# A change to a kernel

A Trainium2 kernel in raw Bass. Each change is traced through the code before it is run; then its result is given, and at the end why.

## The inputs

From the reference program:

~~~python
kernel_name = 'mk_early_fusion_embed_d1_tok_img512_r4_c27e4c'
~~~

The reference program's inputs, by name, type and shape:

~~~text
x: float32 [64, 3, 224, 224]
x_txt: int32 [64, 77]
L0_tok_W: float32 [128, 2352]
L0_tok_b: float32 [128]
L0_tok_class_token: float32 [1, 128]
L0_tok_pos_embed: float32 [65, 128]
L0_txt_p: float32 [1]
L0_attn_Wl: float32 [16, 128, 128]
L0_attn_bl: float32 [16, 128]
L0_attn_Wq: float32 [16, 128, 32]
L0_attn_Wk: float32 [16, 128, 32]
L0_attn_Wv: float32 [16, 128, 32]
L0_attn_Wo: float32 [128, 512]
L0_attn_bo: float32 [128]
L0_ffn_gate_w: float32 [16, 128]
L0_ffn_re_w1: float32 [16, 128, 512]
L0_ffn_re_b1: float32 [16, 512]
L0_ffn_re_w2: float32 [16, 512, 128]
L0_ffn_re_b2: float32 [16, 128]
L0_ffn_se_w1: float32 [2, 128, 512]
L0_ffn_se_b1: float32 [2, 512]
L0_ffn_se_w2: float32 [2, 512, 128]
L0_ffn_se_b2: float32 [2, 128]
~~~

## The kernel

This version passes the check below. Parts that the changes do not touch are left out, as marked.

~~~python
import concourse.bass as bass
from concourse import mybir
from contextlib import ExitStack
F32 = mybir.dt.float32
BF16 = mybir.dt.bfloat16
I32 = mybir.dt.int32
U32 = mybir.dt.uint32
ALU = mybir.AluOpType
ACT = mybir.ActivationFunctionType
AX = mybir.AxisListType
IMAGES, CHANNELS, SIDE = 64, 3, 224
GRID, PATCH = 8, 28
D = 128
PATCHES = GRID * GRID
TEXT = 77
SEQ = 1 + PATCHES + TEXT
TOKENS = IMAGES * SEQ
ROWS = CHANNELS * PATCH
END_TOKEN = 2
HEADS, HD = 16, 32
QUADS, QH = 4, 4
MAIN = 128
TAIL = SEQ - MAIN
# ... lines 24 to 35 left out
SLOTS = FILL_TILES * 128
ASSIGNED = PADDED * TOPK
ROW = D + 1
MASKED = -1e30
LN_EPS = 1e-5
TREE_LEVELS = 6
def build(nc, x, x_txt, tok_W, tok_b, tok_cls, tok_pos, txt_p, Wl, bl, Wq, Wk, Wv, Wo, bo,
          gate_w, re_w1, re_b1, re_w2, re_b2, se_w1, se_b1, se_w2, se_b2, out):
    ctx = ExitStack()
    with ctx:
        def sb(name, shape, dt=F32):
            return ctx.enter_context(nc.sbuf_tensor(name, shape, dt))
        def sem(name):
            return ctx.enter_context(nc.semaphore(name))
        bank = [ctx.enter_context(nc.psum_tensor(f"bank{i}", [128, 512], F32)) for i in range(8)]
        hT = sb("hT", [D, PADDED])
# ... lines 52 to 58 stand in the diff
        centre = sb("centre", [128, 128])
        mean_of = sb("mean_of", [128, 128])
        eps_col = sb("eps_col", [128, 1])
        posT = sb("posT", [D, 1 + PATCHES])
        patch_b = sb("patch_b", [D, 1])
        poly = sb("poly", [D, 1])
        qkv_w = sb("qkv_w", [D, 3, HEADS, HD])
        qkv_b = sb("qkv_b", [128, 3 * QUADS])
        woT = sb("woT", [128, QUADS, D])
        out_b = sb("out_b", [D, 1])
        head_rows = sb("head_rows", [128, QH])
        gate_wT = sb("gate_wT", [D, EXPERTS])
        b1T = sb("b1T", [128, ALL_EXPERTS * FB])
        b2_rows = sb("b2_rows", [ALL_EXPERTS, D])
        work = sb("work", [128, 9600])
        CHUNK_IMAGES = 4
        XT = CHUNK_IMAGES * GRID * SIDE
        x_tile = [region[0:ROWS, u * XT:(u + 1) * XT] for u in range(2)]
        o = 2 * XT
        wl_sb = region[:, o:o + HEADS * D].rearrange("p (h i) -> p h i", h=HEADS)
        o += HEADS * D
        wqkv_sb = region[:, o:o + HEADS * 3 * HD].rearrange("p (h c d) -> p h c d", h=HEADS, c=3)
        o += HEADS * 3 * HD
        wo_sb = region[:, o:o + HEADS * HD]
        assert o + HEADS * HD <= W_ELEMS
# ... lines 84 to 89 stand in the diff
        fold_ev = sem("fold_ev")
        passed = sem("passed")
        def settle(eng):
            eng.sem_inc(passed, 1)
        w_raw = hT[:, 0:CHANNELS * PATCH * PATCH]
        small = hT[:, 2400:2400 + 1024]
        pos_raw = small[0:1 + PATCHES, 0:128]
        cls_raw = small[0:1, 128:256]
        bl_raw = small[0:HEADS, 256:384]
        gate_raw = small[0:EXPERTS, 384:512]
# ... lines 100 to 102 left out
        bo_col = sb("bo_col", [D, 1])
        p_row = sb("p_row", [1, 1])
        poly_row = sb("poly_row", [1, D])
        posc = sb("posc", [D, 2])
# ... lines 107 to 124 left out
            sp.dma_start(b2_rows[0:EXPERTS, :], re_b2).then_inc(ffnb_in, 16)
            sp.dma_start(b2_rows[EXPERTS:ALL_EXPERTS, :], se_b2).then_inc(ffnb_in, 16)
        def setup_pool(pool):
            nc.gpsimd.memset(ident[:, :], 0.0).then_inc(pool_const, 1)
            pool.wait_ge(pool_const, 1)
            nc.gpsimd.affine_select(out=ident[:, :], in_=ident[:, :], compare_op=ALU.not_equal, fill=1.0,
                                    base=0, pattern=[[-1, 128]], channel_multiplier=1).then_inc(pool_const, 1)
            nc.gpsimd.memset(mean_of[:, :], 1.0 / D).then_inc(pool_const, 1)
            nc.gpsimd.memset(eps_col[:, :], LN_EPS).then_inc(pool_const, 1)
            pool.wait_ge(pool_const, 4)
# ... lines 135 to 140 stand in the diff
            pe.wait_ge(pool_const, POOL_CONST)
            pe.wait_ge(patchw_in, 64)
            wv = w_raw.rearrange("p (r c) -> p c r", c=PATCH)
            for j in range(W_BANKS):
                for k in range(4):
                    last = nc.tensor.transpose(bank[j][0:ROWS, k * 128:(k + 1) * 128], wv[:, 4 * j + k, :], ident[:, :])
                last.then_inc(setup_mm, 1)
            pe.wait_ge(dve_const, SETUP_ROWS)
            nc.tensor.transpose(bank[7][:, 0:65], pos_raw, ident[0:65, 0:65])
            nc.tensor.transpose(bank[7][:, 65:66], clsT_src, ident[0:1, 0:1])
            nc.tensor.transpose(bank[7][:, 66:67], poly_row[:, :], ident[0:1, 0:1])
            pe.wait_ge(attnw_in, 112)
            nc.tensor.transpose(bank[7][:, 68:84], bl_raw, ident[0:HEADS, 0:HEADS])
# ... lines 154 to 157 left out
            for j in range(QUADS):
                for k in range(QH):
                    last = nc.tensor.matmul(bank[j][:, k * 96:(k + 1) * 96], wl_sb[:, 4 * j + k, :],
                                            wqkv_sb[:, 4 * j + k, :, :], start=True, stop=True)
                last.then_inc(fold_mm, 1)
            for k in range(QUADS):
                last = nc.tensor.transpose(bank[4][:, k * 128:(k + 1) * 128], wo_sb[:, k * 128:(k + 1) * 128], ident[:, :])
            last.then_inc(fold_mm, 1)
            pe.wait_ge(setup_ev, W_BANKS + 1)
            for c in range(3):
                for h in range(HEADS):
                    q = 32 * (h % QH)
                    last = nc.tensor.matmul(bank[5][q:q + 32, c * QUADS + h // QH:c * QUADS + h // QH + 1],
                                            wqkv_sb[:, h, c, :], blT[:, h:h + 1], start=True, stop=True)
            last.then_inc(fold_mm, 1)
            pe.wait_ge(fold_ev, QUADS + 2)
            for k in range(QUADS):
                last = nc.tensor.matmul(bank[6][:, 0:1], woT[:, k, :], qkv_b[:, 2 * QUADS + k:2 * QUADS + k + 1],
                                        start=(k == 0), stop=(k == QUADS - 1))
            last.then_inc(fold_mm, 1)
        SETUP_ROWS = 16
        def setup_dve_rows(dve):
# ... lines 180 to 183 left out
            while n < D:
# ... lines 185 to 189 left out
                                        ALU.mult).then_inc(dve_const, 1)
                n, done = 2 * n, done + 1
            dve.wait_ge(patchw_in, 64)
            nc.vector.tensor_tensor(clsT_src, cls_raw, pos_raw[0:1, :], ALU.mult).then_inc(dve_const, 1)
            nc.vector.memset(head_rows[:, :], 0.0).then_inc(dve_const, 1)
            dve.wait_ge(dve_const, done + 2)
            for h in range(QH):
                nc.vector.memset(head_rows[32 * h:32 * h + 32, h:h + 1], 1.0).then_inc(dve_const, 1)
            nc.vector.memset(xT[:, TOKENS:], 0.0).then_inc(dve_const, 1)
            nc.vector.memset(hT[:, TOKENS:], 0.0).then_inc(dve_const, 1)
# ... lines 200 to 208 stand in the diff
            nc.vector.tensor_copy(posT[:, :], bank[7][:, 0:65]).then_inc(setup_ev, 1)
            nc.vector.tensor_copy(posc[:, :], bank[7][:, 65:67]).then_inc(setup_ev, 1)
            nc.vector.tensor_copy(gate_wT[:, :], bank[7][:, 84:100]).then_inc(setup_ev, 1)
            nc.vector.tensor_copy(b1T[:, :], bank[7][:, 100:172]).then_inc(setup_ev, 1)
            for j in range(QUADS):
                dve.wait_ge(fold_mm, j + 1)
                nc.vector.tensor_copy(qkv_w[:, :, QH * j:QH * j + QH, :],
                                      bank[j][:, 0:QH * 96].rearrange("p (h c d) -> p c h d", h=QH, c=3)).then_inc(fold_ev, 1)
            dve.wait_ge(fold_mm, QUADS + 1)
            nc.vector.tensor_copy(woT[:, :, :], bank[4][:, :].rearrange("p (k d) -> p k d", k=QUADS)).then_inc(fold_ev, 1)
            dve.wait_ge(fold_mm, QUADS + 2)
            nc.vector.tensor_copy(qkv_b[:, :], bank[5][:, 0:3 * QUADS]).then_inc(fold_ev, 1)
            dve.wait_ge(fold_mm, QUADS + 3)
# ... lines 222 to 225 left out
        wk = [0]
        def carve(n, parts=128):
            a = work[0:parts, wk[0]:wk[0] + n]
            wk[0] += n
            return a
# ... lines 231 to 246 left out
        seq_t = [carve(HALF * SW // 2, TEXT).bitcast(BF16).rearrange("p (b c) -> p b c", c=SW) for _ in range(2)]
        par_t = [carve(HALF * 78 // 2, TEXT).bitcast(BF16).rearrange("p (b c) -> p b c", c=78) for _ in range(2)]
        tree_bc = xT[0:TEXT, 0:IMAGES * TEXT].bitcast(BF16).rearrange("p (k b t) -> p k b t", k=2, t=TEXT)
# ... lines 250 to 260 left out
        def tree_rows_dve(dve):
# ... lines 262 to 289 left out
            assert n[0] == TREE_ROW, n[0]
        TREE_ROW = 21
        def tree_sp(sp):
# ... lines 293 to 295 left out
            for k in range(2):
                src = tree_dram[k:k + 1, :, :].rearrange("k b t -> k (b t)").to_broadcast([TEXT, IMAGES * TEXT])
                sp.dma_start(xT[0:TEXT, 0:IMAGES * TEXT].bitcast(BF16)[:, k * IMAGES * TEXT:(k + 1) * IMAGES * TEXT],
                             src).then_inc(tree_in, 16)
        def tree_pe(pe):
# ... lines 301 to 307 left out
            with pe.Fori(0, TURNS_1) as i:
                patch_piece(pe, i, 0)
                for lv in range(TREE_LEVELS):
                    w = 2 << lv
                    lo, hi = (0, TEXT + w) if lv < TREE_LEVELS - 1 else (TEXT, TEXT + w)
                    for u in range(2):
# ... lines 314 to 319 left out
                        for b in range(HALF):
                            last = nc.tensor.matmul(bank[2 * u][0:TEXT, b * (hi - lo):(b + 1) * (hi - lo)],
                                                    par_t[u][:, b, 0:TEXT], seq_t[u][:, b, lo:hi], start=True, stop=True)
# ... lines 323 to 329 left out
                for u in range(2):
                    pe.wait_ge(tree_ev[u], i * 11 + 11)
                    for b in range(HALF):
                        last = nc.tensor.matmul(bank[2 * u + 1][:, b * TEXT:(b + 1) * TEXT], seq_t[u][:, b, TEXT:TEXT + D],
                                                identb[0:TEXT, 0:TEXT], start=True, stop=True)
                    last.then_inc(tree_mm[u], 1)
        hT_img = hT[:, 0:TOKENS].rearrange("p (b s) -> p b s", s=SEQ)
        def tree_dve(dve):
            for u in range(2):
                dve.sem_inc(tree_h[u], 1)
            dve.wait_ge(tree_colmm, 1)
            nc.vector.tensor_copy(tree_cols, bank[0][0:TEXT, 0:4 * IMAGES].rearrange("p (k b) -> p k b", k=4)).then_inc(tree_col, 1)
            dve.wait_ge(tree_col, 1)
            nc.vector.tensor_copy(lr_cols, tree_cols[:, 2:4, :].rearrange("p k b -> p b k")).then_inc(tree_col, 1)
            dve.wait_ge(tree_col, 2)
            dve.wait_ge(tree_in, 32)
# ... lines 346 to 352 stand in the diff
                for u in range(2):
                    b0 = i * (2 * HALF) + u * HALF
                    nc.vector.tensor_tensor(par_t[u][:, :, 0:TEXT], tree_bc[:, 0, bass.ds(b0, HALF), :],
                                            tree_cols[:, 1, bass.ds(b0, HALF)].unsqueeze(2).to_broadcast([TEXT, HALF, TEXT]),
                                            ALU.is_equal).then_inc(tree_start[u], 1)
                    nc.vector.tensor_tensor(seq_t[u][:, :, 0:TEXT], tree_bc[:, 1, bass.ds(b0, HALF), :],
                                            tree_cols[:, 0, bass.ds(b0, HALF)].unsqueeze(2).to_broadcast([TEXT, HALF, TEXT]),
                                            ALU.is_equal).then_inc(tree_start[u], 1)
                    nc.vector.tensor_copy(seq_t[u][:, :, TEXT:TEXT + 2], lr_cols[:, bass.ds(b0, HALF), :]).then_inc(tree_start[u], 1)
                for lv in range(TREE_LEVELS):
# ... lines 363 to 379 left out
                if more:
                    spread_x(nc.vector, dve, i, PIECES + 2)
                patch_out(dve, i, 1)
                for u in range(2):
                    dve.wait_ge(tree_mm[u], i * 7 + 7)
                    nc.vector.tensor_scalar(hT_img[:, bass.ds(i * (2 * HALF) + u * HALF, HALF), 1 + PATCHES:SEQ],
                                            bank[2 * u + 1][:, 0:HALF * TEXT].rearrange("p (b t) -> p b t", b=HALF),
                                            posc[:, 1:2], None, ALU.mult).then_inc(tree_h[u], 1)
            with dve.Fori(0, TURNS_1 - 1) as i:
# ... lines 389 to 395 stand in the diff
                for lv in range(TREE_LEVELS - 1):
                    for u in range(2):
                        act.wait_ge(tree_mm[u], i * 7 + lv + 1)
                        nc.scalar.copy(par_t[u][:, :, 0:TEXT],
                                       bank[2 * u + 1][0:TEXT, 0:HALF * TEXT].rearrange("p (b t) -> p b t", b=HALF)).then_inc(tree_pw[u], 1)
                    if lv in (1, 3):
                        spread_x(nc.scalar, act, i, 4 + lv)
                if more:
                    spread_x(nc.scalar, act, i, PIECES + 1)
                    spread_x(nc.scalar, act, i, PIECES + 3)
            with act.Fori(0, TURNS_1 - 1) as i:
                turn(i, True)
            turn(TURNS_1 - 1, False)
        CHUNKS = IMAGES // CHUNK_IMAGES
        assert CHUNKS // 2 == TURNS_1
        CP = CHUNK_IMAGES * PATCHES
        x_in = [sem(f"x_in{u}") for u in range(2)]
        patch_ev = [sem(f"patch_ev{u}") for u in range(2)]
        x_v = x.rearrange("b c (g r) w -> b c r g w", r=PATCH)
# ... lines 415 to 424 stand in the diff
            u, k = divmod(n * KP, PATCH)
            turn = i + p // PIECES
            eng.wait_ge(x_in[u], (turn + 1) * (16 * CHANNELS * CHUNK_IMAGES))
# ... lines 428 to 436 stand in the diff
                    sp.dma_start(x_tile[u][c * PATCH:(c + 1) * PATCH, b * GRID * SIDE:(b + 1) * GRID * SIDE],
                                 x_v[bass.ds(b0 + b, 1), c, :, :, :]).then_inc(x_in[u], 16)
        def patch_first_sp(sp):
            for u in range(2):
                load_x(sp, u, u * CHUNK_IMAGES)
        def patch_sp(sp):
            with sp.Fori(1, CHUNKS // 2) as i:
                for u in range(2):
                    sp.wait_ge(xk_dve, i * 4 + (2 * u - 2))
                    sp.wait_ge(xk_act, i * 4 + (2 * u - 2))
                    load_x(sp, u, i * (2 * CHUNK_IMAGES) + u * CHUNK_IMAGES)
        def patch_piece(pe, i, n):
            u, k0 = divmod(n * KP, PATCH)
            if n % 2 == 0:
                pe.wait_ge(xk_dve, i * (PIECES // 2) + (n // 2 + 1))
            else:
                pe.wait_ge(xk_act, i * (PIECES // 2) + (n // 2 + 1))
# ... lines 454 to 456 left out
            for k in range(KP):
                ins = nc.tensor.matmul(bank[4 + u][:, 0:CP], patch_wT[:, k0 + k, :], x_k[n % RING][:, k, :],
                                       start=(k0 + k == 0), stop=(k0 + k == PATCH - 1))
            ins.then_inc(piece_mm, 1)
        def patch_dve(dve):
            dve.sem_inc(piece_mm, RING)
            dve.sem_inc(patch_ev[0], 1)
            dve.sem_inc(patch_ev[1], 1)
            nc.vector.tensor_copy(hT_img[:, :, 0:1].rearrange("p b s -> p (b s)"),
                                  posc[:, 0:1].to_broadcast([D, IMAGES])).then_inc(cls_done, 1)
        def patch_out(dve, i, u):
            dve.wait_ge(piece_mm, i * PIECES + (RING + (u + 1) * (PIECES // 2)))
            nc.vector.scalar_tensor_tensor(
                hT_img[:, bass.ds(i * (2 * CHUNK_IMAGES) + u * CHUNK_IMAGES, CHUNK_IMAGES), 1:1 + PATCHES],
                bank[4 + u][:, 0:CP].rearrange("p (b t) -> p b t", b=CHUNK_IMAGES), patch_b[:, :],
                posT[:, 1:1 + PATCHES].unsqueeze(1).to_broadcast([D, CHUNK_IMAGES, PATCHES]),
                ALU.add, ALU.mult).then_inc(patch_ev[u], 1)
        cls_done = sem("cls_done")
        slot_rows = nc.dram_tensor("slot_rows", (SLOTS + 128 * TOPK, ROW), F32, kind="Internal").ap()
        FT = FILL_TILES // FILLS
        fill = region[:, 0:FT * ROW].rearrange("p (j c) -> p j c", c=ROW)
        fill_ready, fill_out = sem("fill_ready"), sem("fill_out")
        SPARE = 128 * FT
        def fill_pool(pool):
            pool.wait_ge(piece_mm, RING + PIECES * TURNS_1)
            nc.gpsimd.memset(fill, 0.0).then_inc(fill_ready, 1)
            pool.wait_ge(fill_ready, 1)
            nc.gpsimd.iota(fill.bitcast(I32)[:, :, D], pattern=[[1, FT]], base=ASSIGNED,
                           channel_multiplier=FT).then_inc(fill_ready, 1)
        def fill_sp(sp):
            sp.wait_ge(fill_ready, 2)
            rows = slot_rows[0:SLOTS, :].rearrange("(f p j) c -> f p j c", p=128, j=FT)
            for f in range(FILLS):
                sp.dma_start(rows[f, :, :, :], fill).then_inc(fill_out, 16)
            sp.wait_ge(fill_out, 16 * FILLS)
        LW = 2 * SEQ
# ... lines 493 to 495 left out
        class Norm:
            def __init__(self, turns_before):
# ... lines 498 to 500 left out
                self.cx, self.sq, self.sdev, self.rstd = (
                    [work[:, (NU * k + u) * LW:(NU * k + u + 1) * LW] for u in range(NU)] for k in range(4))
# ... lines 503 to 513 left out
            def act(self, act):
                if not self.before:
                    for u in range(NU):
                        act.sem_inc(self.copied[u], 1)
                        act.sem_inc(self.sd[u], 1)
                with act.Fori(0, LCHUNKS // NU) as i:
                    for u in range(NU):
                        act.wait_ge(self.centred[u], i + (self.before + 1))
                        act.wait_ge(self.done[u], i + (self.before + 1))
                        nc.scalar.copy(self.cx[u], bank[u][:, 0:LW]).then_inc(self.copied[u], 1)
# ... lines 524 to 531 left out
            def dve(self, dve):
                if not self.before:
                    for u in range(NU):
                        dve.sem_inc(self.done[u], 1)
                def scale(i, u):
                    dve.wait_ge(self.rs[u], i + (self.before + 1))
                    nc.vector.tensor_tensor(xT[:, bass.ds(i * (NU * LW) + u * LW, LW)], self.cx[u], self.rstd[u],
                                            ALU.mult).then_inc(self.done[u], 1)
                with dve.Fori(0, LCHUNKS // NU) as i:
                    for u in range(NU):
                        dve.wait_ge(self.sd[u], i + (self.before + 2))
                        nc.vector.reciprocal(self.rstd[u], self.sdev[u]).then_inc(self.rs[u], 1)
                        if u:
                            scale(i, u - 1)
                    scale(i, NU - 1)
        norm1 = Norm(0)
        norm2 = Norm(LCHUNKS // NU)
        wk[0] = 0
# ... lines 550 to 556 stand in the diff
        probs = [carve(QH * MAIN) for _ in range(2)]
        probsT = [carve(QH * MAIN) for _ in range(2)]
        catT = carve(QUADS * SEQ).rearrange("p (g s) -> p g s", g=QUADS)
        TR = QH * TAIL
        nmax_t = carve(QUADS, TR)
        rsum_t = carve(QUADS, TR)
# ... lines 563 to 569 stand in the diff
              for u in range(2)]
        QT_AT = QZ_AT + 2 * HEADS * MAIN
        qz_t = [region[:, QT_AT + u * HEADS * TAIL:QT_AT + (u + 1) * HEADS * TAIL].rearrange("p (g h s) -> p g h s", g=QUADS, h=QH)
                for u in range(2)]
# ... lines 574 to 579 stand in the diff
            "s_mm", "max_done", "exp_done", "t_mm", "t_ev", "f_mm", "norm_done"))
        st_mm, maxt_done, expt_done, normt_done, tt_mm, tt_ev, tf_mm, tf_ev = (sem(n) for n in (
            "st_mm", "maxt_done", "expt_done", "normt_done", "tt_mm", "tt_ev", "tf_mm", "tf_ev"))
        ft_ev, o_mm, resid = sem("ft_ev"), sem("o_mm"), sem("resid")
# ... lines 584 to 589 stand in the diff
            pool.wait_ge(mask_ready, 2)
            nc.gpsimd.affine_select(out=mask_main[:, :, :], in_=mask_main[:, :, :], compare_op=ALU.is_ge, fill=MASKED,
                                    base=0, pattern=[[0, QH], [-1, MAIN]], channel_multiplier=1).then_inc(mask_ready, 1)
            pool.wait_ge(mask_ready, 3)
            for h in range(QH):
                for k in range(2):
                    pool.dma_start(mask_tail[h * TAIL:(h + 1) * TAIL, k, MAIN:SEQ],
                                   mask_main[0:TAIL, 0, 0:TAIL]).then_inc(mask_dma, 16)
        MASK_DMA = 16 * 2 * QH
        def qk_fill(pe, u, j, b):
            for k in range(3 * j, min(3 * j + 3, 8)):
                c, g = divmod(k, QUADS)
                last = nc.tensor.matmul(b[:, (k - 3 * j) * SEQ:(k - 3 * j + 1) * SEQ],
                                        qkv_w[:, c, QH * g:QH * g + QH, :], xs[u], start=True, stop=True)
            last.then_inc(qk_mm, 1)
        def v_fill(pe, u, part, b):
            lo, n = ((0, MAIN), (MAIN, TAIL))[part]
            nc.tensor.matmul(b[0:n, :], xs[u][:, lo:lo + n], qkv_w[:, 2, :, :], start=True, stop=True).then_inc(v_mm, 1)
        def s_fill(pe, u, g):
            nc.tensor.matmul(bank[g % 2][:, :], identb[:, :], mask_main[:, :, :], start=True, stop=False)
            for h in range(QH):
                last = nc.tensor.matmul(bank[g % 2][:, h * MAIN:(h + 1) * MAIN], qz[u][:, g, h, 0:MAIN],
                                        qk[u][:, QUADS + g, 0:MAIN], start=False, stop=(h == QH - 1))
            last.then_inc(s_mm, 1)
        def attn_pe(pe):
# ... lines 615 to 628 left out
            with pe.Fori(0, IMAGES // 2) as i:
                for u in range(2):
                    w = 1 - u
                    def st_fill(p):
                        settle(pe)
                        nc.tensor.matmul(bank[7][0:TR, 0:2 * SEQ], identb[0:TR, 0:TR], mask_tail[:, :, :], start=True, stop=False)
                        for k in range(2):
                            last = nc.tensor.matmul(bank[7][0:TR, k * SEQ:(k + 1) * SEQ], qz_t[u][:, 2 * p + k, :, :],
                                                    qk[u][:, QUADS + 2 * p + k, :], start=False, stop=(k == 1))
                        last.then_inc(st_mm, 1)
                    def t_fill(g):
                        pe.wait_ge(norm_done, at(i, u, 4, g + 1))
                        pe.wait_ge(t_ev, at(i, u, 4, g - 2 + 4 + 1))
                        for h in range(QH):
                            last = nc.tensor.transpose(bank[2 + g % 2][:, h * MAIN:(h + 1) * MAIN],
                                                       probs[g % 2][:, h * MAIN:(h + 1) * MAIN], ident[:, :])
                        last.then_inc(t_mm, 1)
                    def f_fill(g):
# ... lines 647 to 650 left out
                        for h in range(QH):
                            c = (QH * g + h) * HD
                            last = nc.tensor.matmul(bank[4][h * HD:(h + 1) * HD, g * MAIN:(g + 1) * MAIN], v_main[u][:, c:c + HD],
                                                    probsT[g % 2][:, h * MAIN:(h + 1) * MAIN], start=True, stop=True)
                        last.then_inc(f_mm, 1)
                    def tt_fill(p):
                        settle(pe)
                        for k in range(2):
                            g = 2 * p + k
                            nc.tensor.transpose(bank[6][:, k * TR:(k + 1) * TR], probs_t[:, g, 0:MAIN], ident[0:TR, 0:TR])
                            last = nc.tensor.transpose(bank[6][0:TAIL, (2 + k) * TR:(3 + k) * TR], probs_t[:, g, MAIN:SEQ],
                                                       ident[0:TR, 0:TR])
                        last.then_inc(tt_mm, 1)
                    pe.wait_ge(expt_done, at(i, u, 4, 4))
# ... lines 665 to 671 stand in the diff
                    t_fill(0)
                    s_fill(pe, u, 2)
                    f_fill(0)
                    pe.wait_ge(qk_ev, at(i, u, 3, 4))
                    qk_fill(pe, w, 2, bank[5])
                    pe.wait_ge(qk_ev, at(i, u, 3, 5))
                    v_fill(pe, w, 0, bank[6])
                    t_fill(1)
                    s_fill(pe, u, 3)
                    pe.wait_ge(expt_done, at(i, u, 4, 2 + 4))
# ... lines 682 to 688 left out
                    pe.wait_ge(normt_done, at(i, u, 2, 1))
                    pe.wait_ge(v_ev, at(i, u, 2, 3))
                    tt_fill(0)
                    f_fill(2)
                    t_fill(3)
                    s_fill(pe, w, 1)
                    pe.wait_ge(normt_done, at(i, u, 2, 2))
                    pe.wait_ge(tt_ev, at(i, u, 4, 2 + 4))
                    tt_fill(1)
                    f_fill(3)
# ... lines 699 to 717 stand in the diff
                nc.gpsimd.tensor_copy(xs[u], xT[:, at_col]).then_inc(xs_ready, 1)
            def spread(u):
                for h in range(QH):
                    nc.gpsimd.tensor_scalar(qz[u][:, :, h, :], qk[u][:, 0:QUADS, 0:MAIN], head_rows[:, h:h + 1], 0.0, ALU.mult, ALU.add).then_inc(qz_ready, 1)
                    nc.gpsimd.tensor_scalar(qz_t[u][:, :, h, :], qk[u][:, 0:QUADS, MAIN:SEQ], head_rows[:, h:h + 1], 0.0, ALU.mult, ALU.add).then_inc(qz_ready, 1)
            for u in range(NU):
# ... lines 724 to 729 stand in the diff
            with pool.Fori(0, IMAGES // 2) as i:
                for u in range(2):
                    pool.wait_ge(v_mm, at(i, u, 2, 2))
                    settle(pool)
                    stage(u, bass.ds(i * (2 * SEQ) + (u + 2) * SEQ, SEQ))
                    pool.wait_ge(qk_ev, at(i, u, 3, 5))
                    settle(pool)
                    spread(1 - u)
        def attn_act(act):
            def v_evac(u, part, b):
                n = (MAIN, TAIL)[part]
                nc.scalar.copy((v_main, v_tail)[part][u][0:n, :], b[0:n, :]).then_inc(v_ev, 1)
            def exps_of(u, g):
                for h in range(QH):
# ... lines 744 to 749 stand in the diff
            v_evac(0, 1, bank[5])
            act.wait_ge(max_done, 1)
            exps_of(0, 0)
            with act.Fori(0, IMAGES // 2) as i:
                for u in range(2):
                    def exps(g):
                        act.wait_ge(max_done, at(i, u, 4, g + 1))
                        act.wait_ge(t_mm, at(i, u, 4, g - 2 + 4 + 1))
                        exps_of(u if g < QUADS else 1 - u, g % QUADS)
                    def tail_exps(p):
                        act.wait_ge(maxt_done, at(i, u, 2, p + 1))
                        act.wait_ge(tt_mm, at(i, u, 2, p + 1))
                        for k in range(2):
                            g = 2 * p + k
                            nc.scalar.activation(probs_t[:, g, :], bank[7][0:TR, k * SEQ:(k + 1) * SEQ], ACT.Exp,
# ... lines 765 to 773 left out
                    v_evac(1 - u, 1, bank[5])
                    exps(4)
                    act.wait_ge(f_mm, at(i, u, 4, 4 + 4))
                    act.wait_ge(o_mm, at(i, u, 1, 1))
                    nc.scalar.copy(catT[:, :, 0:MAIN], bank[4][:, :].rearrange("p (g s) -> p g s", g=QUADS)).then_inc(ft_ev, 1)
        def attn_dve(dve):
            dve.sem_inc(t_ev, 4)
            dve.sem_inc(t_mm, 4)
            dve.sem_inc(tt_mm, 2)
            dve.sem_inc(expt_done, 4)
# ... lines 784 to 790 stand in the diff
                n = min(3, 8 - 3 * j)
                nc.vector.tensor_tensor(qk[u][:, 3 * j:3 * j + n, :], b[:, 0:n * SEQ].rearrange("p (k s) -> p k s", k=n),
                                        qkv_b[:, 3 * j:3 * j + n].unsqueeze(2).to_broadcast([128, n, SEQ]),
                                        ALU.add).then_inc(qk_ev, 1)
# ... lines 795 to 800 stand in the diff
            def inverse_of(u, g):
                nc.vector.reciprocal(rinv[:, QH * g:QH * g + QH], rsum[u][:, QH * g:QH * g + QH]).then_inc(rinv_done, 1)
            def norm_of(g):
                p = probs[g % 2].rearrange("p (h s) -> p h s", h=QH)
                r = rinv[:, QH * g:QH * g + QH]
                nc.vector.tensor_tensor(p, p, r.unsqueeze(2).to_broadcast([128, QH, MAIN]), ALU.mult).then_inc(norm_done, 1)
            for g in range(2):
                dve.wait_ge(s_mm, g + 1)
                maxes_into(0, g)
            dve.wait_ge(exp_done, QH)
# ... lines 811 to 813 left out
            with dve.Fori(0, IMAGES // 2) as i:
                for u in range(2):
# ... lines 816 to 818 left out
                    def tail_maxes(p):
                        dve.wait_ge(st_mm, at(i, u, 2, p + 1))
                        nc.vector.tensor_reduce(nmax_t[:, 2 * p:2 * p + 2], bank[7][0:TR, 0:2 * SEQ].rearrange("p (k s) -> p k s", k=2),
# ... lines 822 to 825 left out
                    def tail_norm(p):
                        dve.wait_ge(rinvt_done, at(i, u, 2, p + 1))
                        t = probs_t[:, 2 * p:2 * p + 2, :]
                        nc.vector.tensor_tensor(t, t, rinv_t[:, 2 * p:2 * p + 2].unsqueeze(2).to_broadcast([TR, 2, SEQ]),
                                                ALU.mult).then_inc(normt_done, 1)
                    def t_evac(g):
                        dve.wait_ge(t_mm, at(i, u, 4, g + 1 + 4))
                        dve.wait_ge(f_mm, at(i, u, 4, g - 2 + 4 + 1))
                        nc.vector.tensor_copy(probsT[g % 2], bank[2 + g % 2][:, :]).then_inc(t_ev, 1)
                    def tt_evac(p):
                        dve.wait_ge(tt_mm, at(i, u, 2, p + 1 + 2))
                        if p == 0:
# ... lines 838 to 844 stand in the diff
                        inverse_of(u if g < QUADS else 1 - u, g % QUADS)
                        dve.wait_ge(rinv_done, at(i, u, 4, g + 1))
                        norm_of(g % QUADS)
                    tail_maxes(0)
                    dve.wait_ge(qk_mm, at(i, u, 3, 4))
                    qk_evac(1 - u, 0, bank[5])
                    dve.wait_ge(qk_mm, at(i, u, 3, 5))
                    qk_evac(1 - u, 1, bank[6])
                    tail_inv(0)
                    t_evac(0)
# ... lines 855 to 859 left out
                    t_evac(1)
                    maxes(3)
                    norm(2)
                    tail_maxes(1)
                    t_evac(2)
                    norm(3)
                    tail_inv(1)
                    tt_evac(0)
                    tail_norm(1)
                    maxes(4)
# ... lines 870 to 877 stand in the diff
                    here = hT[:, bass.ds(i * (2 * SEQ) + u * SEQ, SEQ)]
                    nc.vector.scalar_tensor_tensor(here, bank[4][:, 0:SEQ], out_b[:, :], here, ALU.add, ALU.add).then_inc(resid, 1)
        expert_w = region[:, :].rearrange("p (e w) -> p e w", w=EW)
        LATE = QZ_AT // EW
        early_w, late_w = sem("early_w"), sem("late_w")
        EARLY_W, LATE_W = 32 * LATE, 32 * (ALL_EXPERTS - LATE)
        def w1_blocks(w, k):
            return w[:, k * 128:(k + 1) * 128]
        def w2_blocks(w, k):
            return w[:, HIDDEN + k * 128:HIDDEN + (k + 1) * 128]
        def weights_sp(sp):
            sp.wait_ge(piece_mm, RING + PIECES * TURNS_1)
            sp.wait_ge(fold_mm, QUADS + 3)
# ... lines 891 to 901 left out
        wk[0] = 9600 - KEEP
# ... lines 903 to 909 left out
        before = carve(64).bitcast(BF16)
        ones_b = carve(64).bitcast(BF16)
        assert wk[0] <= 9600, wk[0]
        wk[0] = 0
# ... lines 914 to 925 left out
        ends, starts, n_tiles, last_tile, tiles_f = (carve(EXPERTS) for _ in range(5))
        n_up, n_shift = (carve(EXPERTS).bitcast(I32) for _ in range(2))
        expert_f = top_flat[:, 0:FILL_TILES]
        assert wk[0] <= 9600 - KEEP, (wk[0], 9600 - KEEP)
# ... lines 930 to 936 left out
        def norm2_gate_pe(pe):
            turns, t = LCHUNKS // NU, 0
            for i in range(turns + 1):
# ... lines 940 to 944 left out
                while (t + 1) * 128 <= i * NU * LW:
                    j, n = divmod(t, GB)
                    ins = nc.tensor.matmul(bank[4 + j][:, n * EXPERTS:(n + 1) * EXPERTS],
                                           xT[:, t * 128:(t + 1) * 128], gate_wT[:, :], start=True, stop=True)
# ... lines 949 to 951 left out
            assert t == TILES
# ... lines 953 to 1067 left out
        wk[0] = 0
        x_pass = [carve(PASS) for _ in range(2)]
        act_s = [carve(FB * PASS).rearrange("p (k s) -> p k s", k=FB) for _ in range(SHARED)]
        send = [carve(TOPK * ROW).rearrange("p (k c) -> p k c", k=TOPK) for _ in range(2)]
        send_to = [carve(TOPK).bitcast(U32) for _ in range(2)]
        assert wk[0] <= 9600 - KEEP
# ... lines 1074 to 1078 left out
        def shared_act(act):
            act.wait_ge(gate_done, 1)
            with act.Fori(0, PASSES // 2) as i:
                for v in range(2):
                    act.wait_ge(sh_mm, i * (2 * HIDDENS) + (v + 1) * HIDDENS)
                    nc.scalar.copy(x_pass[v], xT[:, bass.ds(i * (2 * PASS) + v * PASS, PASS)]).then_inc(pass_in, 1)
# ... lines 1085 to 1111 left out
        def shared_dve(dve):
            dve.sem_inc(sh_mm, 2 * HIDDENS)
            dve.sem_inc(sh_act, FB)
            dve.sem_inc(sh_out, SHARED)
            dve.sem_inc(sh_add, 2)
            for a in range(2):
                dve.sem_inc(send_row[a], 3)
            def turn(i, first):
                for v in range(2):
                    for a in range(2):
# ... lines 1122 to 1125 left out
                        nc.vector.tensor_copy(send[a][:, :, 0:D], bank[6 + a][:, 0:128].unsqueeze(1).to_broadcast([128, TOPK, D])).then_inc(send_row[a], 1)
                        nc.vector.tensor_copy(send[a].bitcast(I32)[:, :, D:ROW].rearrange("p k c -> p c k"), row_of[:, tile, :]).then_inc(send_row[a], 1)
# ... lines 1128 to 1145 left out
        def carve_x(n, parts=128):
            a = xT[0:parts, xk[0]:xk[0] + n]
            xk[0] += n
            return a
        slot_x = [carve_x(ROW) for _ in range(STEPS)]
        slot_xT = [carve_x(128) for _ in range(2)]
        tile_w = [carve_x(EW) for _ in range(3)]
        act_r = [carve_x(FB * 128).rearrange("p (k s) -> p k s", k=FB) for _ in range(2)]
        y_row = [carve_x(D) for _ in range(STEPS)]
        y_to = [carve_x(1).bitcast(U32) for _ in range(STEPS)]
        assert xk[0] <= TOKENS
        routed_rows = nc.dram_tensor("routed_rows", (ASSIGNED + SPARE, D), F32, kind="Internal").ap()
# ... lines 1158 to 1179 left out
        def routed_pe(pe):
            def turn(c, got):
                pe.wait_ge(slot_in[c % STEPS], got)
                nc.tensor.transpose(bank[c % 2][:, 0:128], slot_x[c % STEPS][:, 0:D], ident[:, :]).then_inc(turned, 1)
# ... lines 1184 to 1193 left out
            with pe.Fori(0, TURNS) as i:
                for u in range(STEPS):
# ... lines 1196 to 1202 left out
                    for k in range(FB):
                        pe.wait_ge(r_act, i * (STEPS * FB) + (u * FB + k + 1 + FB))
                        last = nc.tensor.matmul(bank[4 + u % 2][:, 0:D], act_r[u % 2][:, k, :], w2_blocks(tile_w[u % 3], k),
# ... lines 1206 to 1215 left out
        def routed_dve(dve):
            dve.sem_inc(r_act, FB)
            dve.sem_inc(r_ev, 2)
            dve.sem_inc(r_out, 2)
# ... lines 1220 to 1223 left out
            def output_of(r):
                nc.vector.tensor_copy(y_row[r], bank[4 + r % 2][:, 0:D]).then_inc(r_ev, 1)
            def turn_out(c):
                nc.vector.tensor_copy(slot_xT[c % 2], bank[c % 2][:, 0:128]).then_inc(turn_ev, 1)
            for c in range(2):
                weights_of(c, slice(c, c + 1))
                dve.wait_ge(turned, c + 1)
                turn_out(c)
            def steps(i, first):
                for u in range(STEPS):
# ... lines 1234 to 1242 left out
                    nc.vector.tensor_copy(y_to[u], slot_x[u].bitcast(U32)[:, D:ROW]).then_inc(to_ready, 1)
# ... lines 1244 to 1258 left out
        z_in = [carve_x(CT * TOPK * D).rearrange("p (t k d) -> p t k d", t=CT, k=TOPK) for _ in range(ZR)]
        obuf = [carve_x(CT * D).rearrange("p (t d) -> p t d", t=CT) for _ in range(OR)]
        combT = [carve_x(CT * 128, ALL_EXPERTS) for _ in range(2)]
# ... lines 1262 to 1268 left out
        def final_pe(pe):
# ... lines 1270 to 1279 left out
            for j in range(CGROUPS):
# ... lines 1281 to 1285 left out
                for t in group(j):
                    at_t = slice((t - j * CT) * 128, (t - j * CT + 1) * 128)
# ... lines 1288 to 1290 left out
        def final_act(act):
            act.wait_ge(comb_const, 2)
            for j in range(CGROUPS):
# ... lines 1294 to 1297 left out
                nc.scalar.copy(combT[j % 2][0:EXPERTS, 0:m], bank[2 + j % 2][0:EXPERTS, 0:m]).then_inc(comb_ev, 1)
# ... lines 1299 to 1341 left out
                sp.wait_ge(y_out[r], 16 * (-(-(CGROUPS - r) // OR)))
        block = ctx.enter_context(nc.Block())
        @block.sync
        def _(sp):
            setup_loads(sp)
            tree_sp(sp)
            patch_sp(sp)
            weights_sp(sp)
            routed_sp(sp)
            final_sp(sp)
# ... lines 1352 to 1357 stand in the diff
            attn_pool(pool)
            gate_pool(pool)
            norm2.pool(pool)
            dispatch_pool(pool)
            routed_pool(pool)
        @block.scalar
        def _(act):
            tree_act(act)
            norm1.act(act)
            attn_act(act)
# ... lines 1368 to 1373 left out
        def _(dve):
# ... lines 1375 to 1388 left out
        def _(pe):
# ... lines 1390 to 1407 left out
def kernel(**inputs):
# ... lines 1409 to 1418 left out
    args.append(nc.dram_tensor("out_0_dram", (IMAGES, SEQ, D), _mybir.dt.float32, kind="ExternalOutput").ap())
# ... lines 1420 to 1422 left out
~~~

## The check

Each version is built for the chip and then run in the instruction-level simulator with its race detector on. The run must end, and the outputs must be finite and agree with the reference within bounds. A version can fail by a data race, a semaphore race, a deadlock, NaN or inf, wrong values, a read of memory that it has not written, or a refusal by the build. The simulator fills memory that was never written with NaN and refuses most reads of bytes that still belong to an earlier tile. The race detector takes semaphore waits and drains, with what follows from them, as order. Queue order serves between TensorE's matmuls and transposes, except in the row-tile case below; on another engine it does not order a compute instruction's write after an earlier compute instruction's read, whatever the distance. It also counts as data races, when nothing orders them, two engines on one PSUM bank and 32-partition quadrant, reads included; two matmuls from different row tiles of one tiling mode into one bank and quadrant; and two Pool instructions in which different Q7 cores both read or both write the same 16 partitions, the cores being counted from each operand's start partition. A wait on an engine's compute instruction covers its earlier compute instructions. Most reads of SBUF or PSUM bytes last written under another tensor's name are refused, padding included.

## Change 1, to the kernel above

~~~diff
--- before.py
+++ after.py
@@ -52,7 +52,7 @@
         xT = sb("xT", [D, TOKENS + 2 * SEQ])
         EW = 2 * HIDDEN + FB
         W_ELEMS = ALL_EXPERTS * EW
-        patch_wT = xT[0:ROWS, 5000:5000 + PATCH * D].rearrange("r (k d) -> r k d", k=PATCH)
+        patch_wT = xT[:, 5000:5000 + PATCH * D].rearrange("r (k d) -> r k d", k=PATCH)
         region = sb("region", [128, W_ELEMS])
         ident = sb("ident", [128, 128])
         identb = sb("identb", [128, 128], BF16)
@@ -84,6 +84,7 @@
         tokens_in, patchw_in, attnw_in, ffnb_in = (sem(n) for n in ("tokens_in", "patchw_in", "attnw_in", "ffnb_in"))
         pool_const = sem("pool_const")
         dve_const = sem("dve_const")
+        zero_rows = sem("zero_rows")
         setup_mm = sem("setup_mm")
         setup_ev = sem("setup_ev")
         fold_mm = sem("fold_mm")
@@ -135,6 +136,11 @@
             nc.gpsimd.tensor_copy(identb[:, :], ident[:, :]).then_inc(pool_const, 1)
             nc.gpsimd.tensor_tensor(centre[:, :], ident[:, :], mean_of[:, :], ALU.subtract).then_inc(pool_const, 1)
             pool.wait_ge(pool_const, POOL_CONST)
+            nc.gpsimd.memset(xT[64:128, 5000:5000 + PATCH * D], 0.0).then_inc(zero_rows, 1)
+            pool.wait_ge(zero_rows, 1)
+            for n in range(RING - 1):
+                nc.gpsimd.memset(xk_at[n][64:128, :], 0.0).then_inc(zero_rows, 1)
+                pool.wait_ge(zero_rows, n + 2)
         POOL_CONST = 6
         W_BANKS = PATCH // 4
         def setup_pe(pe):
@@ -200,9 +206,10 @@
             assert done + 4 + QH == SETUP_ROWS, done
         dve_pow = sem("dve_pow")
         def setup_dve(dve):
+            dve.wait_ge(zero_rows, 1)
             for j in range(W_BANKS):
                 dve.wait_ge(setup_mm, j + 1)
-                nc.vector.tensor_copy(patch_wT[:, 4 * j:4 * j + 4, :],
+                nc.vector.tensor_copy(patch_wT[0:ROWS, 4 * j:4 * j + 4, :],
                                       bank[j][0:ROWS, :].rearrange("p (k d) -> p k d", k=4)).then_inc(setup_ev, 1)
             dve.wait_ge(setup_mm, W_BANKS + 1)
             nc.vector.tensor_copy(blT, bank[7][:, 68:84]).then_inc(setup_ev, 1)
@@ -346,7 +353,7 @@
             dve.wait_ge(setup_ev, SETUP_EV)
             dve.wait_ge(fold_ev, FOLD_EV)
             patch_dve(dve)
-            dve.wait_ge(fold_mm, QUADS + 3)
+            dve.wait_ge(zero_rows, RING)
             for p in (0, 2):
                 spread_x(nc.vector, dve, 0, p)
             def turn(i, more):
@@ -389,7 +396,7 @@
                 turn(i, True)
             turn(TURNS_1 - 1, False)
         def tree_act(act):
-            act.wait_ge(fold_mm, QUADS + 3)
+            act.wait_ge(zero_rows, RING + 1)
             for p in (1, 3):
                 spread_x(nc.scalar, act, 0, p)
             def turn(i, more):
@@ -415,10 +422,10 @@
         PIECES = 8
         KP = 2 * PATCH // PIECES
         RING = 4
-        xk_at = (region[0:ROWS, 2 * XT:2 * XT + KP * CP], region[0:ROWS, 2 * XT + KP * CP:2 * XT + 2 * KP * CP],
-                 work[0:ROWS, wk[0]:wk[0] + KP * CP], work[0:ROWS, wk[0] + KP * CP:wk[0] + 2 * KP * CP])
+        xk_at = (work[:, wk[0]:wk[0] + KP * CP], work[:, wk[0] + KP * CP:wk[0] + 2 * KP * CP],
+                 work[:, wk[0] + 2 * KP * CP:wk[0] + 3 * KP * CP], region[:, 2 * XT:2 * XT + KP * CP])
         x_k = [a.rearrange("r (k n) -> r k n", k=KP) for a in xk_at]
-        assert wk[0] + 2 * KP * CP <= 9600
+        assert wk[0] + 3 * KP * CP <= 9600
         xk_dve, xk_act, piece_mm = sem("xk_dve"), sem("xk_act"), sem("piece_mm")
         def spread_x(engine, eng, i, p):
             n = p % PIECES
@@ -428,9 +435,9 @@
             eng.wait_ge(piece_mm, i * PIECES + (p + 1))
             xv = x_tile[u].rearrange("r (n k) -> r k n", k=PATCH)[:, k:k + KP, :]
             if n % 2 == 0:
-                engine.tensor_copy(x_k[n % RING], xv).then_inc(xk_dve, 1)
+                engine.tensor_copy(x_k[n % RING][0:ROWS, :, :], xv).then_inc(xk_dve, 1)
             else:
-                engine.copy(x_k[n % RING], xv).then_inc(xk_act, 1)
+                engine.copy(x_k[n % RING][0:ROWS, :, :], xv).then_inc(xk_act, 1)
         def load_x(sp, u, b0):
             for b in range(CHUNK_IMAGES):
                 for c in range(CHANNELS):
@@ -550,7 +557,7 @@
         xs = [carve(SEQ) for _ in range(2)]
         qk = [carve(8 * SEQ).rearrange("p (k s) -> p k s", k=8) for _ in range(2)]
         v_main = [carve(HEADS * HD) for _ in range(2)]
-        v_tail = [carve(HEADS * HD, TAIL) for _ in range(2)]
+        v_tail = [carve(HEADS * HD) for _ in range(2)]
         nmax = [carve(HEADS) for _ in range(2)]
         rsum = [carve(HEADS) for _ in range(2)]
         rinv = carve(HEADS)
@@ -563,7 +570,7 @@
         rinv_t = carve(QUADS, TR)
         probs_t = carve(QUADS * SEQ, TR).rearrange("p (g s) -> p g s", g=QUADS)
         probsT_a = carve(QUADS * TR).rearrange("p (g r) -> p g r", g=QUADS)
-        probsT_b = carve(QUADS * TR, TAIL).rearrange("p (g r) -> p g r", g=QUADS)
+        probsT_b = carve(QUADS * TR).rearrange("p (g r) -> p g r", g=QUADS)
         assert wk[0] <= 9600, wk[0]
         QZ_AT = W_ELEMS - 2 * HEADS * SEQ
         qz = [region[:, QZ_AT + u * HEADS * MAIN:QZ_AT + (u + 1) * HEADS * MAIN].rearrange("p (g h s) -> p g h s", g=QUADS, h=QH)
@@ -574,6 +581,7 @@
         mask_main = sb("mask_main", [128, QH, MAIN], BF16)
         mask_tail = sb("mask_tail", [TR, 2, SEQ], BF16)
         mask_ready, mask_dma = sem("mask_ready"), sem("mask_dma")
+        pad_ready = sem("pad_ready")
         qk_mm, qk_ev, v_mm, v_ev = sem("qk_mm"), sem("qk_ev"), sem("v_mm"), sem("v_ev")
         xs_ready, qz_ready = sem("xs_ready"), sem("qz_ready")
         s_mm, max_done, exp_done, t_mm, t_ev, f_mm, norm_done = (sem(n) for n in (
@@ -584,6 +592,10 @@
         rinv_done, rinvt_done = sem("rinv_done"), sem("rinvt_done")
         def at(i, u, per, c):
             return i * (2 * per) + (u * per + c)
+        def zero_last_pool(pool):
+            pool.wait_ge(fold_mm, QUADS + 3)
+            nc.gpsimd.memset(xk_at[RING - 1][64:128, :], 0.0).then_inc(zero_rows, 1)
+            pool.wait_ge(zero_rows, RING + 1)
         def attn_masks_pool(pool):
             nc.gpsimd.memset(mask_main[:, :, :], 0.0).then_inc(mask_ready, 1)
             nc.gpsimd.memset(mask_tail[:, :, :], 0.0).then_inc(mask_ready, 1)
@@ -665,7 +677,7 @@
                     st_fill(0)
                     pe.wait_ge(xs_ready, at(i, u, 1, 2))
                     pe.wait_ge(v_ev, at(i, u, 2, 2))
-                    pe.wait_ge(tf_ev, at(i, u, 1, 1))
+                    pe.wait_ge(tf_ev, at(i, u, QH, QH))
                     qk_fill(pe, w, 0, bank[5])
                     pe.wait_ge(tt_ev, at(i, u, 4, 4))
                     qk_fill(pe, w, 1, bank[6])
@@ -699,19 +711,16 @@
                     pe.wait_ge(v_ev, at(i, u, 2, 4))
                     pe.wait_ge(tt_ev, at(i, u, 4, 4 + 4))
                     for g in range(QUADS):
-                        for h in range(QH):
-                            o = bank[5][h * HD:(h + 1) * HD, g * TAIL:(g + 1) * TAIL]
-                            c, q = (QH * g + h) * HD, h * TAIL
-                            nc.tensor.matmul(o, v_main[u][:, c:c + HD], probsT_a[:, g, q:q + TAIL], start=True, stop=False)
-                            last = nc.tensor.matmul(o, v_tail[u][:, c:c + HD], probsT_b[:, g, q:q + TAIL], start=False, stop=True)
+                        quad = slice(g * 128, (g + 1) * 128)
+                        o = bank[5][:, g * TR:(g + 1) * TR]
+                        nc.tensor.matmul(o, v_main[u][:, quad], probsT_a[:, g, :], start=True, stop=False)
+                        last = nc.tensor.matmul(o, v_tail[u][:, quad], probsT_b[:, g, :], start=False, stop=True)
                     last.then_inc(tf_mm, 1)
                     pe.wait_ge(ft_ev, at(i, u, 1, 1))
-                    for lo, hi in ((0, MAIN), (MAIN, SEQ)):
-                        if lo:
-                            pe.wait_ge(tf_ev, at(i, u, 1, 2))
-                        for g in range(QUADS):
-                            last = nc.tensor.matmul(bank[4][:, lo:hi], woT[:, g, :], catT[:, g, lo:hi],
-                                                    start=(g == 0), stop=(g == QUADS - 1))
+                    pe.wait_ge(tf_ev, at(i, u, QH, 2 * QH))
+                    for g in range(QUADS):
+                        last = nc.tensor.matmul(bank[4][:, 0:SEQ], woT[:, g, :], catT[:, g, :],
+                                                start=(g == 0), stop=(g == QUADS - 1))
                     last.then_inc(o_mm, 1)
         def attn_pool(pool):
             def stage(u, at_col):
@@ -724,6 +733,9 @@
                 pool.wait_ge(norm1.done[u], norm1.over)
             stage(0, slice(0, SEQ))
             stage(1, slice(SEQ, 2 * SEQ))
+            for u in range(2):
+                nc.gpsimd.memset(v_tail[u], 0.0).then_inc(pad_ready, 1)
+            nc.gpsimd.memset(probsT_b, 0.0).then_inc(pad_ready, 1)
             pool.wait_ge(dve_const, SETUP_ROWS)
             pool.wait_ge(qk_ev, 3)
             spread(0)
@@ -744,6 +756,7 @@
                     n = QH * g + h
                     nc.scalar.activation(probs[g % 2][:, h * MAIN:(h + 1) * MAIN], bank[g % 2][:, h * MAIN:(h + 1) * MAIN],
                                          ACT.Exp, bias=nmax[u][:, n:n + 1], accum_out=rsum[u][:, n:n + 1]).then_inc(exp_done, 1)
+            act.wait_ge(pad_ready, 3)
             act.wait_ge(v_mm, 1)
             v_evac(0, 0, bank[6])
             act.wait_ge(v_mm, 2)
@@ -784,7 +797,7 @@
             dve.sem_inc(f_mm, 4)
             dve.sem_inc(tf_mm, 1)
             dve.sem_inc(tt_ev, 4)
-            dve.sem_inc(tf_ev, 1)
+            dve.sem_inc(tf_ev, QH)
             dve.sem_inc(resid, 1)
             dve.sem_inc(o_mm, 1)
             def qk_evac(u, j, b):
@@ -795,6 +808,7 @@
             for j in range(3):
                 dve.wait_ge(qk_mm, j + 1)
                 qk_evac(0, j, bank[5 + j % 2])
+            dve.wait_ge(pad_ready, 3)
             def maxes_into(u, g):
                 nc.vector.tensor_reduce(nmax[u][:, QH * g:QH * g + QH], bank[g % 2][:, :].rearrange("p (h s) -> p h s", h=QH),
                                         AX.X, ALU.max, negate=True).then_inc(max_done, 1)
@@ -838,7 +852,7 @@
                             dve.wait_ge(tf_mm, at(i, u, 1, 1))
                         nc.vector.tensor_copy(probsT_a[:, 2 * p:2 * p + 2, :],
                                               bank[6][:, 0:2 * TR].rearrange("p (k r) -> p k r", k=2)).then_inc(tt_ev, 1)
-                        nc.vector.tensor_copy(probsT_b[:, 2 * p:2 * p + 2, :],
+                        nc.vector.tensor_copy(probsT_b[0:TAIL, 2 * p:2 * p + 2, :],
                                               bank[6][0:TAIL, 2 * TR:4 * TR].rearrange("p (k r) -> p k r", k=2)).then_inc(tt_ev, 1)
                     def norm(g):
                         dve.wait_ge(exp_done, at(i, u, 16, 4 * g + 4))
@@ -870,8 +884,10 @@
                     t_evac(3)
                     tt_evac(1)
                     dve.wait_ge(tf_mm, at(i, u, 1, 1 + 1))
-                    nc.vector.tensor_copy(catT[:, :, MAIN:SEQ],
-                                          bank[5][:, 0:QUADS * TAIL].rearrange("p (g s) -> p g s", g=QUADS)).then_inc(tf_ev, 1)
+                    for h in range(QH):
+                        rows = slice(h * HD, (h + 1) * HD)
+                        own = bank[5][rows, 0:QUADS * TR].rearrange("p (g h s) -> p g h s", g=QUADS, h=QH)
+                        nc.vector.tensor_copy(catT[rows, :, MAIN:SEQ], own[:, :, h, :]).then_inc(tf_ev, 1)
                     norm(4)
                     maxes(5)
                     dve.wait_ge(o_mm, at(i, u, 1, 1 + 1))
@@ -1352,6 +1368,7 @@
         @block.gpsimd
         def _(pool):
             setup_pool(pool)
+            zero_last_pool(pool)
             attn_masks_pool(pool)
             fill_pool(pool)
             norm1.pool(pool)
~~~

### Trace

1. Hunks in order.
 - `patch_wT` takes all 128 rows of `xT` 5000..8583.
 - New semaphore `zero_rows`.
 - `setup_pool` gains four Pool memsets on partitions 64:128: `patch_wT` and ring slots 0 to 2.
 - `setup_dve` waits `zero_rows` 1 and writes only 0:ROWS.
 - `tree_dve` swaps its `fold_mm` wait for `zero_rows` RING; `tree_act` swaps its own for RING + 1.
 - `xk_at`: slots 0 to 2 in `work`, slot 3 in `region`. `spread_x` writes 0:ROWS.
 - `v_tail` and `probsT_b` get 128 rows. New `pad_ready` and `zero_last_pool`.
 - `tf_ev` counts QH per image: two PE waits, the DVE seed and the increments.
 - Tail product: one 128-column matmul pair per g into bank 5. Output projection: one group into bank 4.
 - Pool adds three pad memsets; ACT and DVE wait for them. `probsT_b` copy goes to 0:TAIL. The `catT` tail copy becomes four row blocks. `zero_last_pool` is called after `setup_pool`.

2. Constants: ROWS = 84, SEQ = 142, TAIL = 14, TR = 56, KP = 7, CP = 256, slot = 1792 columns, XT = 7168. TOKENS = 9088.

3. Does every contraction row of the patch matmul hold written data? `patch_wT` columns 5000..8583: Pool writes rows 64..127, DVE rows 0..83. Together they cover 0..127. Rows 64..83 are written twice; `dve.wait_ge(zero_rows, 1)` precedes the DVE copies. `tree_bc` reaches column 2·4928/2 = 4928, below 5000, and the tail memset begins at 9088, so neither touches the weights.

4. Ring rows. Pool zeroes slots 0, 1, 2: `zero_rows` goes 1, 2, 3, 4. `zero_last_pool` makes it 5. Even pieces are DVE's, slots 0 and 2, behind a wait for 4; odd pieces are ACT's, slots 1 and 3, behind a wait for 5. PE waits `xk_dve` or `xk_act` before each piece, which carries the Pool writes to it. Later pieces (p = 4..7 and PIECES + 0..3) write only rows 0..83, so the zeros in 84..127 stay through the last turn.

5. Slot 3 lies at `region` 14336..16127, inside `wl_sb` (14336..16383). Can the memset hit weights still being read? PE increments `fold_mm` four times for the quads, then once each for `woT`, `bank[5]` and `bank[6]`: 7 = QUADS + 3. Pool waits for 7 first, and a PE wait covers its earlier reads. ACT writes slot 3 after 5, so it inherits that order. DVE no longer needs the fold wait for slots 0 and 2, which are now in `work`; `setup_dve` also prints `dve.wait_ge(fold_mm, QUADS + 3)`.

6. Can the three `work` slots collide with tree buffers? They begin at the `wk[0]` reached after the tree carves, and `assert wk[0] + 3 * KP * CP <= 9600` needs `wk[0]` at most 4224. Lines 231 to 246 are left out, so the total cannot be formed; the printed `seq_t` and `par_t` carves take roughly 1100 columns if SW is near 206. The cost is unseen rather than suspicious.

7. Pool cores. A memset starting at partition 64 has a different core-to-partition mapping from a full one. The Trainium skill's GPSIMD page says consecutive Pool instructions are no barrier between cores, so a completion wait is needed. Before the first stands `pool.wait_ge(pool_const, POOL_CONST)`; each memset is followed by its own wait, up to 5, before the mask memsets. The three pad memsets span all partitions from 0, as `stage` does, and touch other bytes.

8. Could the Pool insertion deadlock? Fold matmuls need DMA, `dve_const`, `setup_ev`, `fold_ev` and `pool_const`. Of Pool's new work, DVE needs only `zero_rows` 1 there, issued before the fold wait. PE never waits on a mask for the fold. The chain ends.

9. Norm1 reuses `work` over the ring slots. `nc.scalar.copy(self.cx[u], bank[u]...)` waits `centred`, from PE queued after the patch matmuls, so ring reads are done. Region loads wait for all of `piece_mm`, which follows slot 3's zeroing through ACT.

10. Pads. `carve` counts columns only, so offsets do not move: `v_tail` 3580..4603, `probsT_b` 8104..8327. Pool memsets them after `norm1.done[u]` reaches `over` for every u, hence after the norm's readers. ACT waits `pad_ready` 3 before its first `v_evac`, DVE before any `tt_evac`. PE reads after `v_ev` and `tt_ev`. Rows 14..127 of both operands are then 0. Pool issues pads before waiting `qk_ev` 3, and DVE produces those three before waiting `pad_ready`: no cycle.

11. Tail product. For g, `quad` holds four heads' 32 columns, as c = (4g + h)·32. Output rows 32h..32h+31 by columns g·56 + h·14 + s hold head h's values against head h's probabilities; other blocks are cross terms. `own[:, :, h, :]` on rows 32h picks exactly the diagonal, shape [32, 4, 14], matching `catT[rows, :, MAIN:SEQ]`. Bank use is 224 of 512 columns. Each g opens with start=True, clearing bits of the bank, but the earlier g is already closed, so its data stays; the second matmul finds its own bits set and adds. By the Trainium skill's PSUM page only bits are cleared, so finished columns survive.

12. `tf_ev` counts. Seed 4. (i=0,u=0): first wait 4, after four copies 8, second wait 8. (0,1): 8, then 12. Middle i=16,u=0: first 16·8+4 = 132; value 4+4·32 = 132. Last (31,1): first 31·8+4+4 = 256, value 4+4·63 = 256; second 260, reached by the 64th image. All four reads of bank 5 are thus finished before `qk_fill(pe, w, 0, bank[5])`.

13. Is `catT` safe with a single group? PE reads it after `ft_ev` and all four tail copies. DVE overwrites the tail next turn only after its own `o_mm` wait of this turn; ACT waits `o_mm` too. Bank 4 is written at 0..141 after ACT's read (`ft_ev`), and DVE reads it after `o_mm`. The moved `tf_ev` wait cannot lock: DVE's copies need `tf_mm`, already issued, and come before `norm(4)`.

14. The next-turn `probsT_b` write waits `tf_mm` at p = 0, and `v_tail` is double buffered by u with the printed waits unaltered. The DVE blocks start at 0, 32, 64, 96 on both sides, which is legal.

15. No fault emerges. The riskiest new access is PE reading `v_tail` and `probsT_b` over all 128 rows, closed by `act.wait_ge(pad_ready, 3)` and `dve.wait_ge(pad_ready, 3)`; next is slot 3, closed by `pool.wait_ge(fold_mm, QUADS + 3)`. The residue is the hidden carve total. The version is expected to pass.

Verdict before the run: it passes the check (chance of passing: 88 in 100).

### Result

The version passed the check. It also gave the right result on a Trainium2 chip.

## Why change 1 passed

A near version failed with a data race:

~~~text
RaceCondition: Serialization hazard (Pool instruction with Q7 core 0 writing SBUF partitions 64-79 then Pool instruction with Q7 core 4 writing SBUF partitions 64-79): the earlier instruction is Pool instruction #16 and engine Pool is only synchronized with Pool instructions through #12 when the current instruction issues; two Q7 cores both reading, or both writing, the same 16 SBUF partitions at the same time can corrupt data and hang the Pool engine (seen on trn2 hardware). Make the Pool engine wait for the earlier instruction's completion before it issues the current one.
Earlier instruction:
[cut]
~~~

From that version to this one:

~~~diff
--- before.py
+++ after.py
@@ -138,6 +138,8 @@
             pool.wait_ge(pool_const, POOL_CONST)
             nc.gpsimd.memset(xT[64:128, 5000:5000 + PATCH * D], 0.0).then_inc(zero_rows, 1)
-            for a in xk_at[0:RING - 1]:
-                nc.gpsimd.memset(a[64:128, :], 0.0).then_inc(zero_rows, 1)
+            pool.wait_ge(zero_rows, 1)
+            for n in range(RING - 1):
+                nc.gpsimd.memset(xk_at[n][64:128, :], 0.0).then_inc(zero_rows, 1)
+                pool.wait_ge(zero_rows, n + 2)
         POOL_CONST = 6
         W_BANKS = PATCH // 4
@@ -594,4 +596,5 @@
             pool.wait_ge(fold_mm, QUADS + 3)
             nc.gpsimd.memset(xk_at[RING - 1][64:128, :], 0.0).then_inc(zero_rows, 1)
+            pool.wait_ge(zero_rows, RING + 1)
         def attn_masks_pool(pool):
             nc.gpsimd.memset(mask_main[:, :, :], 0.0).then_inc(mask_ready, 1)
~~~

The easiest place to break was Pool's switch from operands starting at partition 64 to operands starting at 0. The memsets of `xT[64:128, ...]` and `xk_at[n][64:128, :]` put core 0 on partitions 64-79. The next, `nc.gpsimd.memset(mask_main[:, :, :], 0.0)`, starts at 0 and puts core 4 there. The bytes differ; the 16 partitions are the same.

The near version's message reports this: core 0, then core 4, both writing partitions 64-79. Its earlier instruction is Pool #16, with Pool synchronized only through #12. It does not name the pair; likely it is the `xk_at[RING - 1]` memset against the `mask_main` memset. The wait on `fold_mm` stands before that memset and says nothing of its completion.

Here `pool.wait_ge(zero_rows, RING + 1)` stands between them. The count is 1 + 3 + 1 = 5, so the value 5 needs every zeroing memset to have finished. The waits in the ring loop separate memsets that all start at 64 and share one core map; whether they are needed was not run alone.

The deciding rule, on two cores and the same 16 partitions, comes from the message. The Trainium skill's GPSIMD page adds that consecutive Pool instructions are not a barrier between the cores. The right result on the chip is the run's own evidence.

The trace in hindsight. The forecast was right. Step 7 decided it: it names the other core mapping of a memset that starts at 64 and the waits "up to 5, before the mask memsets". The recounts hold: 4224 columns as the ceiling for `wk[0]`, `v_tail` 3580..4603, `probsT_b` 8104..8327, and `tf_ev` at 132, 256 and 260. Step 6 rested on left-out carves, and the pass settles that the assert holds. Step 9 rested in part on left-out norm and PE lines, and step 8 on the left-out fold waits of PE; the pass shows no race or deadlock there in the simulator. Step 15 ranked the pad reads above the switch of start partition, which is where the near version broke.

To carry over. When a change adds Pool instructions whose operands start at a nonzero partition, find the Pool instructions before and after them with another start partition in which a different Q7 core reads, or writes, the same 16 partitions as they do, and check that a wait for completion or an explicit drain on Pool stands in between, even when the two touch different tensors.
